# A change to a kernel

A Trainium2 kernel in Tile. Each change is traced through the code before it is run; then its result is given, and at the end why.

## The inputs

From the reference program:

~~~python
kernel_name = 'mk_xattn_ffn_d1_seqx_r2_36c7b2'
~~~

The reference program's inputs, by name, type and shape:

~~~text
x: float32 [32, 100, 512]
ctx_1024: float32 [32, 722, 512]
L0_xattn_WQ: float32 [512, 512]
L0_xattn_WK: float32 [512, 512]
L0_xattn_WV: float32 [512, 512]
L0_xattn_Wfc: float32 [512, 512]
L0_xattn_bfc: float32 [512]
L0_ffn_gate_w: float32 [16, 512]
L0_ffn_Wg: float32 [16, 1024, 512]
L0_ffn_Wu: float32 [16, 1024, 512]
L0_ffn_Wd: float32 [16, 512, 1024]
L0_ffn_Ws_g: float32 [1024, 512]
L0_ffn_Ws_u: float32 [1024, 512]
L0_ffn_Ws_d: float32 [512, 1024]
~~~

## The kernel

This version passes the check below.

~~~python
from contextlib import ExitStack, nullcontext
import concourse.bass as bass
import concourse.tile as tile
from concourse import mybir
from concourse._compat import with_exitstack
F32 = mybir.dt.float32
FR = mybir.dt.float32r
U32 = mybir.dt.uint32
AF = mybir.ActivationFunctionType
ALU = mybir.AluOpType
AX = mybir.AxisListType
PSUM = bass.MemoryType.PSUM
B, S, D, H, DK = 32, 100, 512, 16, 32
T = B * S
NE, CAP, FF = 16, 12, 1024
NC4 = D // 128
NFC = FF // 128
NSB = 8
SB = T // NSB
TCKW = dict(schedule_with_timeline_sim=True)
FB = dict(x1=6, xn=2, g=2, h=2)
KVB = [2, 2, 3, 3, 3, 3, 3, 3, 3]
KSTART = [sum(KVB[:j]) for j in range(len(KVB))]
KMAX = 384
KS = 1
FC_AT = 9
BUF = dict(cr=4, raw=6, cx=8, x=5, v=2, kk=2, kt=3, vt=2, q=3, p=5, pt=5, y=2, pj=2, sc=1, tr=2)
GROUPS = [3, 2, 2, 3, 3, 3, 3, 3, 3]
GMAX = 384
NSLOT = B * CAP
NST = NSLOT // 128
EPS = 1e-5
NEG = -3.0e38
ISCALE = 1.0 / (DK ** 0.5)
def f32(ap):
    return ap.bitcast(F32)
class Env:
    pass
def mm3(nc, out, terms, first=True, last=True, by_term=False):
    seq = [(t, p) for p in ((0, 0), (0, 1), (1, 0)) for t in terms]
    if by_term:
        seq = [(t, p) for t in terms for p in ((0, 0), (0, 1), (1, 0))]
    n = len(seq)
    for i, (t, (a, b)) in enumerate(seq):
        r = nc.tensor.matmul(out, t[0][a], t[1][b],
                             start=(first and i == 0), stop=(last and i == n - 1))
    return r.ins
def attention(tc, K, F):
    nc = tc.nc
    with ExitStack() as ctx, ExitStack() as kvctx:
        def pool(name, bufs, stack=ctx, **kw):
            return stack.enter_context(tc.tile_pool(name=name, bufs=bufs, **kw))
        wqp = pool("a_wq", 1)
        xn1 = pool("a_xn1", 1)
        ktp = pool("a_kt", BUF["kt"])
        qp = pool("a_q", BUF["q"])
        cst = pool("a_c", 1)
        stp = pool("a_st", 3)
        vp = pool("a_v", BUF["v"])
        pp = pool("a_p", BUF["p"])
        ptp = pool("a_pt", BUF["pt"])
        yp = pool("a_y", BUF["y"])
        wvp = pool("a_wv", 1, kvctx, side="right")
        vtp = pool("a_vt", BUF["vt"], kvctx, side="right")
        raw = pool("a_raw", BUF["raw"], kvctx, side="right")
        wkp = pool("a_wk", 1, kvctx, side="right")
        kkp = pool("a_kk", BUF["kk"], kvctx, side="right")
        crp = pool("a_cr", BUF["cr"], kvctx, side="right")
        cxp = pool("a_cx", BUF["cx"], kvctx, side="right")
        xp = pool("a_x", BUF["x"], kvctx, side="right")
        xnp = [pool("a_xn0", 1, kvctx, side="right"), xn1]
        scctx = ctx.enter_context(ExitStack())
        ps_kv = pool("a_kv", BUF["pj"], space=PSUM)
        ps_sc = pool("a_sc", BUF["sc"], scctx, space=PSUM, side="right")
        ps_ms = pool("a_ms", BUF["tr"], space=PSUM)
        mask = cst.tile([S, S], F32, name="mask")
        WH, WL = [], []
        for w, wpool in enumerate((wkp, wvp, wqp)):
            WH.append(wpool.tile([128, NC4, D], FR, name=f"wh{w}"))
            WL.append(wpool.tile([128, NC4, D], FR, name=f"wl{w}"))
        nsb = K.nsb
        def split(hi, lo, src, eng=None):
            nc.scalar.copy(hi, src)
            (eng or nc.vector).tensor_tensor(lo, src, f32(hi), ALU.subtract)
        def load_w(w, dk):
            r = raw.tile([128, D], F32, name="raw")
            nc.sync.dma_start(r, K.wA[w, :, dk, :])
            return r
        def split_w(w, dk, r):
            split(WH[w][:, dk, :], WL[w][:, dk, :], r)
        def load_wc(w, c):
            r = raw.tile([128, D], F32, name="raw")
            nc.sync.dma_start(r.rearrange("p (d n) -> p d n", d=NC4),
                              K.wA[w, :, :, c * 128:(c + 1) * 128])
            return r
        def split_wc(w, c, r, eng=None):
            cs = slice(c * 128, (c + 1) * 128)
            split(WH[w][:, :, cs], WL[w][:, :, cs], r.rearrange("p (d n) -> p d n", d=NC4), eng)
        cur = {}
        def ctx_load(j, d):
            t0, n = KSTART[j] * 128, KVB[j] * 128
            cr = crp.tile([128, KMAX], F32, name="cr")
            nc.sync.dma_start(cr[:, 0:n], K.ctxT[d, :, t0:t0 + n])
            cur["cr", j, d] = cr
        def ctx_split(j, d, eng=nc.gpsimd):
            n = KVB[j] * 128
            cr = cur.pop(("cr", j, d))
            h = cxp.tile([128, KMAX], FR, name="cxh")
            l = cxp.tile([128, KMAX], FR, name="cxl")
            nc.scalar.copy(h[:, 0:n], cr[:, 0:n])
            eng.tensor_tensor(l[:, 0:n], cr[:, 0:n], f32(h[:, 0:n]), ALU.subtract)
            cur.setdefault(("ch", j), []).append(h)
            cur.setdefault(("cl", j), []).append(l)
        def x_load(sb, b):
            if b == 0:
                cur["xh", sb] = xnp[sb % 2].tile([128, NC4, SB], FR, name="xnh")
                cur["xl", sb] = xnp[sb % 2].tile([128, NC4, SB], FR, name="xnl")
            xt = xp.tile([S, D], F32, name="xt")
            r0 = (sb * 4 + b) * S
            nc.sync.dma_start(xt, K.x[r0:r0 + S, :])
            cur["x", sb, b] = xt
        def x_stats(sb, b):
            st = stp.tile([S, 6], F32, name="bst")
            mv = stp.tile([S, 2], F32, name="mv")
            rs = stp.tile([S, 1], F32, name="rs")
            nc.vector.bn_stats(st, cur["x", sb, b])
            nc.vector.bn_aggr(mv, st)
            nc.gpsimd.tensor_scalar(rs, mv[:, 1:2], EPS, None, ALU.add)
            nc.gpsimd.tensor_tensor(rs, rs, K.nhalf[0:S, 0:1], ALU.pow)
            cur["mv", sb, b] = mv, rs
        def x_norm(sb, b):
            xt = cur["x", sb, b]
            mv, rs = cur["mv", sb, b]
            nc.vector.tensor_scalar(xt, xt, mv[:, 0:1], rs, ALU.subtract, ALU.mult)
        def x_turn(sb, b):
            xt = cur["x", sb, b]
            tp = ps_ms.tile([128, NC4, 128], F32, name="ms")
            for dk in range(NC4):
                nc.tensor.transpose(tp[:, dk, 0:S], xt[:, dk * 128:(dk + 1) * 128],
                                    K.ident[0:S, 0:S])
            cs = slice(b * S, (b + 1) * S)
            split(cur["xh", sb][:, :, cs], cur["xl", sb][:, :, cs], tp[:, :, 0:S])
        def vproj(j, i):
            ps = ps_kv.tile([128, D], F32, name="kv")
            cs = slice(i * 128, (i + 1) * 128)
            ch, cl = cur["ch", j], cur["cl", j]
            mm3(nc, ps, [((ch[d][:, cs], cl[d][:, cs]),
                          (WH[1][:, d, :], WL[1][:, d, :])) for d in range(NC4)],
                by_term=(j == 0))
            return ps
        def vkeep(j, i, ps):
            v = vtp.tile([128, D], F32, name="vt")
            nc.scalar.copy(v, ps)
            t0 = (KSTART[j] + i) * 128
            nc.sync.dma_start(K.vD[t0:t0 + 128, :], v)
        def kproj(j, c):
            n = KVB[j] * 128
            cs = slice(c * 128, (c + 1) * 128)
            ch, cl = cur["ch", j], cur["cl", j]
            pk = ps_kv.tile([128, D], F32, name="kv")
            mm3(nc, pk[:, 0:n], [((WH[0][:, d, cs], WL[0][:, d, cs]),
                                  (ch[d][:, 0:n], cl[d][:, 0:n])) for d in range(NC4)],
                by_term=(j == 0))
            return pk
        def kkeep(j, c, pk):
            t0, n = KSTART[j] * 128, KVB[j] * 128
            kk = kkp.tile([128, KMAX], F32, name="kk")
            nc.scalar.copy(kk[:, 0:n], pk[:, 0:n])
            nc.sync.dma_start(K.kD[:, c, t0:t0 + n], kk[:, 0:n])
        def kload(u):
            sb, c = divmod(u, NC4)
            kt = ktp.tile([128, SB], F32, name="kt")
            nc.sync.dma_start(kt, K.kD[:, c, sb * SB:(sb + 1) * SB])
            cur["k", u] = kt
        def vload(sb):
            v = vp.tile([S, 4, D], F32, name="v")
            nc.sync.dma_start(v, K.vD[sb * SB:(sb + 1) * SB, :].rearrange("(b s) d -> s b d", b=4))
            for b in range(4):
                cur["v", sb, b] = v[:, b, :]
        def qproj(u):
            sb, c = divmod(u, NC4)
            cs = slice(c * 128, (c + 1) * 128)
            nh, nl = cur["xh", sb], cur["xl", sb]
            pq = ps_kv.tile([128, D], F32, name="kv")
            mm3(nc, pq[:, 0:SB], [((WH[2][:, d, cs], WL[2][:, d, cs]),
                                   (nh[:, d, :], nl[:, d, :])) for d in range(NC4)])
            return pq
        def qkeep(u, pq):
            q = qp.tile([128, SB], F32, name="q")
            nc.scalar.copy(q, pq[:, 0:SB])
            cur["q", u] = q
        def scores(u):
            q, kt = cur["q", u], cur["k", u]
            sc = ps_sc.tile([S, 4, D], F32, name="sc")
            for b in range(4):
                cs = slice(b * S, (b + 1) * S)
                for h in range(4):
                    rows = slice(32 * h, 32 * h + 32)
                    nc.tensor.matmul(sc[:, h, cs], q[rows, cs], kt[rows, cs], start=True, stop=True)
            cur["sc", u] = sc
        def sm_max(u, hb):
            sc = cur["sc", u]
            p = pp.tile([S, 2, 4, S], F32, name="p")
            mx = stp.tile([S, 8], F32, name="mx")
            for bb in range(2):
                b = hb * 2 + bb
                cs = slice(b * S, (b + 1) * S)
                for h in range(4):
                    nc.vector.tensor_tensor_reduce(
                        out=p[:, bb, h, :], in0=sc[:, h, cs], in1=mask, scale=ISCALE,
                        scalar=NEG, op0=ALU.add, op1=ALU.max,
                        accum_out=mx[:, bb * 4 + h:bb * 4 + h + 1])
            pv = p.rearrange("p b h k -> p (b h) k")
            cur["p", u, hb] = p, pv, mx
        def sm_sub(u, hb):
            p, pv, mx = cur["p", u, hb]
            nc.gpsimd.tensor_tensor(pv, pv, mx[:, :, None].to_broadcast([S, 8, S]), ALU.subtract)
        def sm_exp(u, hb):
            pv = cur["p", u, hb][1]
            nc.scalar.activation(pv, pv, AF.Exp)
        def sm_sum(u, hb):
            p, pv, mx = cur["p", u, hb]
            sm = stp.tile([S, 8], F32, name="sm")
            nc.vector.tensor_reduce(sm, pv, AX.X, ALU.add)
            nc.vector.reciprocal(sm, sm)
            cur["sm", u, hb] = sm
        def sm_mul(u, hb):
            pv, sm = cur["p", u, hb][1], cur["sm", u, hb]
            nc.gpsimd.tensor_tensor(pv, pv, sm[:, :, None].to_broadcast([S, 8, S]), ALU.mult)
        def p_turn(u, b):
            p = cur["p", u, b // 2][0]
            tp = ps_ms.tile([128, NC4, 128], F32, name="ms")
            for h in range(4):
                nc.tensor.transpose(tp[0:S, h, 0:S], p[:, b % 2, h, :], K.ident[0:S, 0:S])
            cur["tp", u, b] = tp
        def p_keep(u, b):
            pt = ptp.tile([S, 4, S], F32, name="pt")
            nc.scalar.copy(pt, cur["tp", u, b][0:S, :, 0:S])
            cur["pt", u, b] = pt
        def values(u):
            sb, c = divmod(u, NC4)
            ys = ps_ms.tile([128, NC4, 128], F32, name="ms")
            for b in range(4):
                pt, v = cur["pt", u, b], cur["v", sb, b]
                for h in range(4):
                    d0 = c * 128 + 32 * h
                    nc.tensor.matmul(ys[32 * h:32 * h + 32, b, 0:S], v[:, d0:d0 + 32],
                                     pt[:, h, :], start=True, stop=True)
            cur["y", u] = ys
        def y_keep(u):
            sb, c = divmod(u, NC4)
            y = yp.tile([128, SB], F32, name="y")
            nc.scalar.copy(y.rearrange("p (b s) -> p b s", b=4), cur["y", u][:, :, 0:S])
            q = nc.scalar if u == nsb * NC4 - 1 else nc.sync
            q.dma_start(K.yD[c, :, sb * SB:(sb + 1) * SB], y)
        NU = nsb * NC4
        blocks = range(2, len(KVB))
        def prologue():
            nc.gpsimd.dma_start(mask, K.mask)
            wk = [load_wc(0, 0)]
            for d in range(NC4):
                ctx_load(0, d)
            wk += [load_wc(0, c) for c in range(1, NC4)]
            wv = [load_w(1, 0), load_w(1, 1)]
            split_wc(0, 0, wk[0])
            for d in range(NC4):
                ctx_split(0, d, nc.vector)
            wv.append(load_w(1, 2))
            for b in range(2):
                x_load(0, b)
            p0 = kproj(0, 0)
            split_wc(0, 1, wk[1])
            wv.append(load_w(1, 3))
            kkeep(0, 0, p0)
            p0 = kproj(0, 1)
            split_wc(0, 2, wk[2])
            split_wc(0, 3, wk[3])
            for b in range(2, 4):
                x_load(0, b)
            for d in range(NC4):
                ctx_load(1, d)
            wq = [load_wc(2, 0), load_wc(2, 1)]
            kkeep(0, 1, p0)
            p0 = kproj(0, 2)
            split_w(1, 0, wv[0])
            split_w(1, 1, wv[1])
            kkeep(0, 2, p0)
            p0 = kproj(0, 3)
            split_w(1, 2, wv[2])
            x_stats(0, 0)
            split_w(1, 3, wv[3])
            wq += [load_wc(2, 2), load_wc(2, 3)]
            kkeep(0, 3, p0)
            p0 = vproj(0, 0)
            x_norm(0, 0)
            x_stats(0, 1)
            x_stats(0, 2)
            x_norm(0, 1)
            x_stats(0, 3)
            for d in range(NC4):
                ctx_split(1, d, nc.vector)
            x_norm(0, 2)
            x_norm(0, 3)
            vkeep(0, 0, p0)
            p0 = vproj(0, 1)
            split_wc(2, 0, wq[0])
            for d in range(NC4):
                ctx_load(2, d)
            x_load(1, 0)
            vkeep(0, 1, p0)
            for c in range(NC4):
                kkeep(1, c, kproj(1, c))
                if c == 0:
                    for b in range(4):
                        x_turn(0, b)
                if c:
                    split_wc(2, c, wq[c], nc.gpsimd)
                    ctx_split(2, c - 1)
                else:
                    kload(0)
            ctx_load(3, 0)
            vkeep(1, 0, vproj(1, 0))
        with tc.manual_schedule():
            prologue()
            for u in range(NU):
                sb, c = divmod(u, NC4)
                mine, a, back = u < NU, u - 1, u - 2
                a = a if a >= 0 else None
                back = back if back >= 0 else None
                j, ck = divmod(u - KS, NC4)
                j += 2
                kv = mine and j in blocks
                vv = kv and ck < KVB[j]
                jn, d = divmod(u + NC4 - KS, NC4)
                jn += 2
                jl, dl = divmod(u + NC4 + 2 - KS, NC4)
                jl += 2
                xs = mine and sb + 1 < nsb
                end = u - (NU - 3)
                if mine:
                    if u > 0:
                        kload(u)
                    if jl in blocks and (jl, dl) != (3, 0):
                        ctx_load(jl, dl)
                    sn, bn = divmod(u + 5, NC4)
                    if sn < nsb:
                        x_load(sn, bn)
                if FC_AT <= u < FC_AT + NC4:
                    fr = load_w(3, u - FC_AT)
                if u == FC_AT + NC4:
                    F.load_consts()
                if end == 0:
                    F.chunk_load()
                    F.chunk_load()
                if end == 1:
                    pr.add(0)
                    pr.stats(0)
                    pr.rsqrt(0)
                if end == 2:
                    pr.add(2)
                    pr.stats(2)
                    pr.rsqrt(1)
                    pr.store(0)
                if a is not None:
                    scores(a)
                if u - 3 >= 0:
                    y_keep(u - 3)
                if a is not None:
                    sm_max(a, 0)
                    sm_sub(a, 0)
                    sm_max(a, 1)
                    sm_sub(a, 1)
                if end == 0:
                    pr.bias(0)
                if end == 1:
                    pr.bias(1)
                if end == 2:
                    pr.rsqrt(2)
                if mine:
                    qkeep(u, qproj(u))
                if a is not None:
                    sm_exp(a, 0)
                if end == 0:
                    pr.split_y(0)
                if back is not None:
                    p_turn(back, 0)
                    p_turn(back, 1)
                    p_keep(back, 0)
                    p_keep(back, 1)
                if xs:
                    x_stats(sb + 1, c)
                if end == 0:
                    pr.split_y(1)
                if end == 2:
                    pr.norm(1)
                if a is not None:
                    sm_exp(a, 1)
                    sm_sum(a, 0)
                    sm_mul(a, 0)
                if kv:
                    kkeep(j, ck, kproj(j, ck))
                if end == 1:
                    pr.fc(1)
                    pr.norm(0)
                    F.chunk_split(0, 0)
                if end == 2:
                    pr.turn(0)
                    pr.norm(2)
                if mine and c == 1:
                    vload(sb)
                if back is not None:
                    p_turn(back, 2)
                    p_turn(back, 3)
                    p_keep(back, 2)
                    p_keep(back, 3)
                if xs:
                    x_norm(sb + 1, c)
                if a is not None:
                    sm_sum(a, 1)
                    sm_mul(a, 1)
                if end == 0:
                    pr.split_y(2)
                if end == 1:
                    pr.bias(2, nc.vector)
                    pr.add(1)
                    pr.stats(1)
                if mine and jn in blocks:
                    ctx_split(jn, d)
                if FC_AT <= u < FC_AT + NC4:
                    F.fc_split(u - FC_AT, fr)
                if u == 0:
                    vkeep(1, 1, vproj(1, 1))
                if vv:
                    vkeep(j, ck, vproj(j, ck))
                if xs:
                    x_turn(sb + 1, c)
                if end == 0:
                    pr.fc(0)
                if end == 1:
                    pr.fc(2)
                if end == 2:
                    F.chunk_split(0, 1)
                    pr.turn(1)
                if back is not None:
                    values(back)
                if end == -1:
                    kvctx.close()
                    F.open_first()
                    pr = F.prep(0, lambda: ps_kv.tile([128, D], F32, name="kv"),
                                lambda: ps_ms.tile([128, NC4, 128], F32, name="ms"))
                    pr.load_y()
                    for i in range(pr.nt):
                        pr.load_x(i)
            last = NU - 1
            pr.store(1)
            scores(last)
            y_keep(last - 2)
            for hb in range(2):
                sm_max(last, hb)
                sm_sub(last, hb)
            for b in range(4):
                p_turn(last - 1, b)
                p_keep(last - 1, b)
            pr.turn(2)
            values(last - 1)
            for hb in range(2):
                sm_exp(last, hb)
                sm_sum(last, hb)
                sm_mul(last, hb)
                if hb == 0:
                    y_keep(last - 1)
                    pr.logits()
                    F.chunk_split(0, 2)
            pr.store(2)
            F.chunk_split(1)
            scctx.close()
            F.open_gu()
            F.begin(pr.done())
            pr.tokens()
            for b in range(4):
                p_turn(last, b)
                p_keep(last, b)
            F.begun()
            values(last)
            y_keep(last)
class FeedForward:
    def __init__(self, tc, K, top):
        self.tc, self.K, self.nc = tc, K, tc.nc
        self.starts = [sum(GROUPS[:g]) for g in range(len(GROUPS))]
        self.sw, self.raws, self.asked, self.nxt = {}, {}, 0, 0
        self.pend = None
        self.scat = {}
        def pool(name, bufs):
            return top.enter_context(tc.tile_pool(name=name, bufs=bufs, side="right"))
        wfp = pool("f_wf", 1)
        self.wfh = wfp.tile([128, NC4, D], FR, name="wfh")
        self.wfl = wfp.tile([128, NC4, D], FR, name="wfl")
        self.bfc = wfp.tile([128, D], F32, name="bfc")
        self.base = wfp.tile([128, 4], F32, name="base")
        self.gr = wfp.tile([128, NC4, NE], F32, name="gr")
        self.gw = wfp.tile([128, NC4, 64], FR, name="gw")
        self.LG = wfp.tile([128, T // 128, NE], F32, name="LG")
        self.stacks = [top.enter_context(ExitStack()) for _ in range(3)]
    def load_consts(self):
        nc, K, gw, gr = self.nc, self.K, self.gw, self.gr
        nc.sync.dma_start(self.bfc, K.bfc)
        nc.sync.dma_start(self.base, K.base)
        nc.sync.dma_start(gr, K.gwT)
        nc.gpsimd.memset(f32(gw), 0.0)
        nc.scalar.copy(gw[:, :, 0:NE], gr)
        nc.vector.tensor_tensor(gw[:, :, 32:32 + NE], gr, f32(gw[:, :, 0:NE]), ALU.subtract)
    def fc_split(self, d, r):
        nc = self.nc
        nc.scalar.copy(self.wfh[:, d, :], r)
        nc.vector.tensor_tensor(self.wfl[:, d, :], r, f32(self.wfh[:, d, :]), ALU.subtract)
    def pool(self, k, name, bufs, **kw):
        return self.stacks[k].enter_context(
            self.tc.tile_pool(name=name, bufs=bufs, reuse_waits="tile", **kw))
    def open_first(self):
        def pool(name, bufs):
            return self.pool(0, name, bufs, side="right")
        self.stp = pool("f_st", 4)
        self.bigp = pool("f_big", 2)
        self.yp = pool("f_y", 1)
        self.rawp = pool("f_raw", 2)
        self.x1p = pool("f_x1", FB["x1"])
        self.xnp = pool("f_xn", FB["xn"])
        self.wp = [pool("f_w0", 1), pool("f_w1", 1)]
        self.xtp = [pool("f_xt0", 1)]
        self.gp = pool("f_g", FB["g"])
        self.hp = pool("f_h", FB["h"])
    def open_gu(self):
        self.ps_gu = self.pool(1, "f_gu", 3, space=PSUM, side="right")
    def open_rest(self):
        def pool(name, bufs, **kw):
            return self.pool(2, name, bufs, **kw)
        self.wp += [pool(f"f_w{f}", 1) for f in range(2, NFC)]
        self.xtp.append(pool("f_xt1", 1))
        self.cst = pool("f_c", 1)
        self.ps_m = pool("f_m", 2, space=PSUM)
        self.ps_dn = pool("f_dn", 3, space=PSUM)
    def xt_tiles(self):
        p = self.xtp[self.nxt % 2]
        self.nxt += 1
        return (p.tile([128, NC4, GMAX], FR, name="xh"), p.tile([128, NC4, GMAX], FR, name="xl"))
    def chunk_load(self):
        n = self.asked
        if n < NFC * (self.K.ne + 1):
            self.raws[n] = self.rawp.tile([128, 3 * D], F32, name="wraw")
            self.nc.sync.dma_start(self.raws[n], self.K.wE[n // NFC, n % NFC])
            self.asked += 1
    def chunk_split(self, n, part=None):
        nc, f = self.nc, n % NFC
        if n not in self.sw:
            hl = self.wp[f].tile([128, 2, 3 * D], FR, name=f"whl{f}")
            self.sw[n] = hl[:, 0, :], hl[:, 1, :]
        h, l = self.sw[n]
        r = self.raws[n]
        cs = slice(0, 3 * D) if part is None else slice(part * D, (part + 1) * D)
        nc.scalar.copy(h[:, cs], r[:, cs])
        nc.vector.tensor_tensor(l[:, cs], r[:, cs], f32(h[:, cs]), ALU.subtract)
        if part in (None, 2):
            self.chunk_load()
    def prep(self, g, pm=None, pt=None):
        if pm is None:
            pm = lambda: self.ps_m.tile([128, D], F32, name="m")
            pt = lambda: pm().rearrange("p (c t) -> p c t", c=NC4)
        return Prep(self, g, pm, pt)
    def gate_up(self, n, xh, xl, nt):
        return self.hidden(nt, *self.gate_up_mm(n, xh, xl, nt))
    def gate_up_mm(self, n, xh, xl, nt):
        nc, t = self.nc, nt * 128
        wh, wl = self.sw[n]
        pg = self.ps_gu.tile([128, D], F32, name="gu")
        pu = self.ps_gu.tile([128, D], F32, name="gu")
        for o, p in ((0, pg), (D, pu)):
            mm3(nc, p[:, 0:t], [((wh[:, o + d * 128:o + d * 128 + 128],
                                  wl[:, o + d * 128:o + d * 128 + 128]),
                                 (xh[:, d, 0:t], xl[:, d, 0:t])) for d in range(NC4)])
        return pg, pu, wh, wl
    def hidden(self, nt, pg, pu, wh, wl):
        nc, t = self.nc, nt * 128
        g = self.gp.tile([128, GMAX], F32, name="g")
        nc.scalar.activation(g[:, 0:t], pg[:, 0:t], AF.Gelu)
        nc.vector.tensor_tensor(g[:, 0:t], g[:, 0:t], pu[:, 0:t], ALU.mult)
        hh = self.hp.tile([128, GMAX], FR, name="hh")
        hl = self.hp.tile([128, GMAX], FR, name="hl")
        nc.scalar.copy(hh[:, 0:t], g[:, 0:t])
        nc.vector.tensor_tensor(hl[:, 0:t], g[:, 0:t], f32(hh[:, 0:t]), ALU.subtract)
        return hh, hl, wh, wl
    def down(self):
        if not self.pend:
            return
        acc, f, nt, sink, (hh, hl, wh, wl) = self.pend
        self.pend = None
        for i in range(nt):
            cs = slice(i * 128, (i + 1) * 128)
            if f == 0:
                acc.append(self.ps_dn.tile([128, D], F32, name="dn"))
            mm3(self.nc, acc[i], [((hh[:, cs], hl[:, cs]), (wh[:, 2 * D:], wl[:, 2 * D:]))],
                first=(f == 0), last=(f == NFC - 1))
            if f == NFC - 1:
                sink(i, acc[i])
    def begin(self, ready):
        self.ready = {0: ready}
        xh, xl, x1s = ready
        self.started = self.gate_up_mm(0, xh, xl, GROUPS[0])
    def begun(self):
        self.started = self.hidden(GROUPS[0], *self.started)
    def job(self, e, xh, xl, nt, sink, mid, post):
        acc = []
        for f in range(NFC):
            if self.started:
                parts, self.started = self.started, None
            else:
                parts = self.gate_up(e * NFC + f, xh, xl, nt)
            for p in mid.get(f, []):
                p()
            self.down()
            self.pend = acc, f, nt, sink, parts
            for p in post.get(f, []):
                p()
    def run(self):
        self.open_rest()
        ng = len(GROUPS)
        for g, nt in enumerate(GROUPS):
            mid, post = {}, {}
            def at(d, f, *calls):
                d.setdefault(f, []).extend(calls)
            if g == 0:
                for f in range(NFC - 2):
                    at(post, f, lambda f=f: self.chunk_split(f + 2))
            if g + 1 < ng:
                p = self.prep(g + 1)
                at(post, 0, p.load_y, *[lambda i=i: p.load_x(i) for i in range(p.nt)])
                at(post, 1, *[lambda i=i: p.bias(i) for i in range(p.nt)])
                at(post, 1, p.split_y)
                for i in range(p.nt):
                    at(mid, 2 + i, lambda p=p, i=i: p.fc(i))
                    at(post, 2 + i, lambda p=p, i=i: p.ln(i))
                    at(post, 3 + i, lambda p=p, i=i: p.store(i))
                    at(mid, 4 + i, lambda p=p, i=i: p.turn(i))
                at(mid, 7, p.logits)
                at(post, 7, p.tokens)
            if g == ng - 1:
                r = Route(self)
                at(mid, 0, lambda: r.turn(0, 12))
                at(mid, 1, lambda: r.turn(12, 12), lambda: r.turn(24, 1))
                at(post, 1, r.load)
                at(post, 2, *[lambda j=j: r.top(j) for j in range(4)], r.exchange)
                at(mid, 4, r.slots)
                at(post, 4, lambda: self.gather(0, r))
                for i in range(NST):
                    at(mid, 7, lambda i=i: self.gturn(0, i))
                for f in range(1, NFC):
                    at(post, f, lambda f=f: self.chunk_split(NFC + f - 1))
            xh, xl, x1s = self.ready.pop(g)
            self.job(0, xh, xl, nt, self.shared_sink(self.starts[g], x1s), mid, post)
            if g + 1 < ng:
                self.ready[g + 1] = p.done()
            if g + 2 == ng:
                Route.softmax(self)
        self.route = r
        for e in range(self.K.ne):
            mid, post = {}, {}
            if e + 1 < self.K.ne:
                at(post, 0, lambda: self.gather(e + 1, r))
                for i in range(NST):
                    at(mid, 3 + i, lambda i=i: self.gturn(e + 1, i))
                at(post, 0, lambda: self.chunk_split(NFC * (e + 2) - 1))
                for f in range(1, NFC):
                    at(post, f, lambda f=f: self.chunk_split(NFC * (e + 2) + f - 1))
            else:
                at(post, 0, lambda: self.chunk_split(NFC * (e + 2) - 1))
            xh, xl = self.xg
            self.job(e + 1, xh, xl, NST, self.expert_sink(e), mid, post)
        self.down()
    def shared_sink(self, t0, x1s):
        def sink(i, ps):
            self.nc.vector.tensor_tensor(x1s[i], ps, x1s[i], ALU.add)
            self.nc.sync.dma_start(self.K.out[(t0 + i) * 128:(t0 + i + 1) * 128, :], x1s[i])
        return sink
    def gather(self, e, r):
        nc = self.nc
        self.gx = self.bigp.tile([128, NST, D], F32, name="big")
        for j in range(NST):
            i = e * NST + j
            nc.gpsimd.indirect_dma_start(
                out=self.gx[:, j, :], out_offset=None, in_=self.K.xn,
                in_offset=bass.IndirectOffsetOnAxis(ap=r.isl[:, i:i + 1], axis=0))
    def gturn(self, e, j):
        nc = self.nc
        if j == 0:
            self.xg = self.xt_tiles()
        xh, xl = self.xg
        tp = self.ps_m.tile([128, D], F32, name="m")
        for d in range(NC4):
            nc.tensor.transpose(tp[:, d * 128:(d + 1) * 128],
                                self.gx[:, j, d * 128:(d + 1) * 128], self.K.ident)
        tv = tp.rearrange("p (c t) -> p c t", c=NC4)
        cs = slice(j * 128, (j + 1) * 128)
        nc.scalar.copy(xh[:, :, cs], tv)
        nc.vector.tensor_tensor(xl[:, :, cs], tv, f32(xh[:, :, cs]), ALU.subtract)
    def expert_sink(self, e):
        nc, tc, scat, r = self.nc, self.tc, self.scat, self.route
        def sink(j, ps):
            i = e * NST + j
            o = self.x1p.tile([128, D], F32, name="x1")
            nc.scalar.activation(o, ps, AF.Copy, scale=r.wsl[:, i:i + 1])
            ins = nc.gpsimd.indirect_dma_start(
                out=self.K.out, out_offset=bass.IndirectOffsetOnAxis(ap=r.isl[:, i:i + 1], axis=0),
                in_=o, in_offset=None, compute_op=ALU.add).ins
            for x in scat.get(e, []):
                tc.declare_no_dep(ins, x, reason="one expert's slots are different tokens")
            for x in scat.get(e - 1, []):
                tc.add_manual_dep(ins, x.name, mybir.DependencyInfo(
                    mybir.DependencyClass.Sync, mybir.DependencyReason.DATA))
            scat.setdefault(e, []).append(ins)
        return sink
class Prep:
    def __init__(self, F, g, pm, pt):
        self.F, self.pm, self.pt = F, pm, pt
        self.t0, self.nt = F.starts[g], GROUPS[g]
        self.xb, self.ps, self.mv, self.xn = {}, {}, {}, {}
        self.xh = None
    def load_y(self):
        F, n, t0 = self.F, self.nt * 128, self.t0
        self.yr = F.bigp.tile([128, NC4, GMAX], F32, name="big")
        F.nc.sync.dma_start(self.yr[:, :, 0:n],
                            F.K.yD[:, :, t0 * 128:t0 * 128 + n].rearrange("c p t -> p c t"))
    def split_y(self, i=None):
        nc, yr, n = self.F.nc, self.yr, self.nt * 128
        if not i:
            self.yh = self.F.yp.tile([128, NC4, GMAX], FR, name="yh")
            self.yl = self.F.yp.tile([128, NC4, GMAX], FR, name="yl")
        cs = slice(0, n) if i is None else slice(i * 128, (i + 1) * 128)
        nc.scalar.copy(self.yh[:, :, cs], yr[:, :, cs])
        nc.vector.tensor_tensor(self.yl[:, :, cs], yr[:, :, cs], f32(self.yh[:, :, cs]), ALU.subtract)
    def rows(self, i):
        return slice((self.t0 + i) * 128, (self.t0 + i + 1) * 128)
    def load_x(self, i):
        self.xb[i] = self.F.x1p.tile([128, D], F32, name="x1")
        self.F.nc.sync.dma_start(self.xb[i], self.F.K.x[self.rows(i), :])
    def bias(self, i, eng=None):
        (eng or self.F.nc.gpsimd).tensor_tensor(self.xb[i], self.xb[i], self.F.bfc, ALU.add)
    def fc(self, i):
        F, cs = self.F, slice(i * 128, (i + 1) * 128)
        self.ps[i] = self.pm()
        mm3(F.nc, self.ps[i], [((self.yh[:, d, cs], self.yl[:, d, cs]),
                                (F.wfh[:, d, :], F.wfl[:, d, :])) for d in range(NC4)])
    def add(self, i):
        self.F.nc.vector.tensor_tensor(self.xb[i], self.ps.pop(i), self.xb[i], ALU.add)
    def stats(self, i):
        F, nc = self.F, self.F.nc
        st = F.stp.tile([128, 6], F32, name="bst")
        mv = F.stp.tile([128, 2], F32, name="mv")
        nc.vector.bn_stats(st, self.xb[i])
        nc.vector.bn_aggr(mv, st)
        self.mv[i] = mv
    def rsqrt(self, i):
        F, nc = self.F, self.F.nc
        rs = F.stp.tile([128, 1], F32, name="rs")
        nc.gpsimd.tensor_scalar(rs, self.mv[i][:, 1:2], EPS, None, ALU.add)
        nc.gpsimd.tensor_tensor(rs, rs, F.K.nhalf[:, 0:1], ALU.pow)
        self.mv[i] = self.mv[i], rs
    def norm(self, i):
        F, nc = self.F, self.F.nc
        mv, rs = self.mv[i]
        xn = F.xnp.tile([128, D], F32, name="xn")
        nc.vector.tensor_scalar(xn, self.xb[i], mv[:, 0:1], rs, ALU.subtract, ALU.mult)
        self.xn[i] = xn
    def ln(self, i):
        self.add(i)
        self.stats(i)
        self.rsqrt(i)
        self.norm(i)
    def store(self, i):
        self.F.nc.sync.dma_start(self.F.K.xn[self.rows(i), :], self.xn[i])
    def turn(self, i):
        F, nc, cs = self.F, self.F.nc, slice(i * 128, (i + 1) * 128)
        if self.xh is None:
            self.xh, self.xl = F.xt_tiles()
        tv = self.pt()
        for d in range(NC4):
            nc.tensor.transpose(tv[:, d, :], self.xn[i][:, d * 128:(d + 1) * 128], F.K.ident)
        nc.scalar.copy(self.xh[:, :, cs], tv)
        nc.vector.tensor_tensor(self.xl[:, :, cs], tv, f32(self.xh[:, :, cs]), ALU.subtract)
    def logits(self):
        F, nc, n = self.F, self.F.nc, self.nt * 128
        lg = self.pm()
        for t, xx in enumerate((self.xh, self.xl)):
            for d in range(NC4):
                nc.tensor.matmul(lg[0:64, 0:n], F.gw[:, d, :], xx[:, d, 0:n],
                                 start=(t == 0 and d == 0), stop=(t == 1 and d == NC4 - 1))
        lt = F.yp.tile([NE, D], F32, name="so")
        nc.scalar.copy(lt[:, 0:n], lg[32:32 + NE, 0:n])
        nc.vector.tensor_tensor(lt[:, 0:n], lt[:, 0:n], lg[0:NE, 0:n], ALU.add)
        self.lt = lt
    def tokens(self):
        F, nc, nt, t0 = self.F, self.F.nc, self.nt, self.t0
        tk = self.pm()
        for i in range(nt):
            nc.tensor.transpose(tk[:, i * NE:(i + 1) * NE], self.lt[:, i * 128:(i + 1) * 128],
                                F.K.ident[0:NE, 0:NE])
        nc.vector.tensor_copy(F.LG[:, t0:t0 + nt, :],
                              tk[:, 0:nt * NE].rearrange("p (i e) -> p i e", e=NE))
    def done(self):
        return self.xh, self.xl, [self.xb[i] for i in range(self.nt)]
class Route:
    def __init__(self, F):
        self.F, self.nc = F, F.nc
    @staticmethod
    def softmax(F):
        nc, LG, NT = F.nc, F.LG, T // 128
        sm = F.cst.tile([128, 2, NT], F32, name="rsm")
        nc.vector.tensor_reduce(sm[:, 0], LG, AX.X, ALU.max)
        nc.vector.tensor_tensor(LG, LG, sm[:, 0, :, None].to_broadcast([128, NT, NE]), ALU.subtract)
        nc.scalar.activation(LG, LG, AF.Exp)
        nc.vector.tensor_reduce(sm[:, 1], LG, AX.X, ALU.add)
        nc.vector.reciprocal(sm[:, 1], sm[:, 1])
        nc.vector.tensor_tensor(LG, LG, sm[:, 1, :, None].to_broadcast([128, NT, NE]), ALU.mult)
    def turn(self, b0, nb):
        F, nc = self.F, self.nc
        so = F.bigp.tile([128, NC4, GMAX], F32, name="big").rearrange("p c t -> p (c t)")
        for t0 in range(0, nb, 4):
            nt = min(4, nb - t0)
            tb = F.ps_m.tile([128, D], F32, name="m")
            for i in range(nt):
                nc.tensor.transpose(tb[0:NE, i * 128:(i + 1) * 128], F.LG[:, b0 + t0 + i, :],
                                    F.K.ident)
            nc.vector.tensor_copy(so[0:NE, t0 * 128:(t0 + nt) * 128], tb[0:NE, 0:nt * 128])
        nc.sync.dma_start(F.K.sD[:, b0 * 128:(b0 + nb) * 128], so[0:NE, 0:nb * 128])
    def load(self):
        F, nc = self.F, self.nc
        sc = F.bigp.tile([128, NC4, GMAX], F32, name="big")
        self.sv, self.s2 = sc[:, :, 0:S], sc[:, :, S:2 * S]
        nc.sync.dma_start(self.sv, F.K.sD.rearrange("e (b t) -> (e b) t", t=S)
                          .rearrange("(p j) t -> p j t", j=4))
        self.v8 = F.cst.tile([128, 4, 16], F32, name="v8")
        self.i8 = F.cst.tile([128, 4, 16], U32, name="i8")
    def top(self, j):
        nc, v8, i8, sv, s2 = self.nc, self.v8, self.i8, self.sv, self.s2
        nc.vector.max(v8[:, j, 0:8], sv[:, j, :])
        nc.vector.max_index(i8[:, j, 0:8], v8[:, j, 0:8], sv[:, j, :])
        nc.vector.match_replace(s2[:, j, :], v8[:, j, 0:8], sv[:, j, :], -1.0)
        nc.vector.max(v8[:, j, 8:16], s2[:, j, :])
        nc.vector.max_index(i8[:, j, 8:16], v8[:, j, 8:16], s2[:, j, :])
    def exchange(self):
        F, nc = self.F, self.nc
        pk = F.cst.tile([128, 2, 4, CAP], F32, name="pk")
        nc.vector.tensor_copy(pk[:, 0], self.v8[:, :, 0:CAP])
        nc.vector.tensor_copy(pk[:, 1], self.i8[:, :, 0:CAP])
        nc.vector.tensor_tensor(pk[:, 1], pk[:, 1],
                                F.base[:, :, None].to_broadcast([128, 4, CAP]), ALU.add)
        nc.sync.dma_start(F.K.rD.rearrange("t (p s) -> p t s", p=128),
                          pk.rearrange("p t j c -> p t (j c)"))
        self.rr = F.cst.tile([NE * NST, 2, 128], F32, name="rr")
        nc.sync.dma_start(self.rr, F.K.rD.rearrange("t (i l) -> i t l", l=128))
    def slots(self):
        F, nc, n = self.F, self.nc, NE * NST
        ps = F.ps_m.tile([128, D], F32, name="m")
        for t in range(2):
            nc.tensor.transpose(ps[:, t * n:(t + 1) * n], self.rr[:, t, :], F.K.ident[0:n, 0:n])
        self.wsl = F.cst.tile([128, n], F32, name="wsl")
        self.isl = F.cst.tile([128, n], U32, name="isl")
        nc.vector.tensor_copy(self.wsl, ps[:, 0:n])
        nc.vector.tensor_copy(self.isl, ps[:, n:2 * n])
@with_exitstack
def tile_kernel(ctx, tc, x, ctxT, wA, wE, bfc, gwT, ident, mask, base, out):
    nc = tc.nc
    K = Env()
    K.nsb, K.ne = NSB, NE
    K.x, K.ctxT, K.wA, K.wE, K.bfc, K.gwT, K.mask, K.base, K.out = \
        x, ctxT, wA, wE, bfc, gwT, mask, base, out
    dram = ctx.enter_context(tc.tile_pool(name="dram", bufs=1, space=bass.MemoryType.DRAM))
    K.kD = dram.tile([128, NC4, T], F32, name="kD")
    K.vD = dram.tile([T, D], F32, name="vD")
    K.yD = dram.tile([NC4, 128, T], F32, name="yD")
    K.xn = dram.tile([T, D], F32, name="xnD")
    K.sD = dram.tile([NE, T], F32, name="sD")
    K.rD = dram.tile([2, NE * NSLOT], F32, name="rD")
    top = ctx.enter_context(tc.tile_pool(name="top", bufs=1))
    K.ident = top.tile([128, 128], F32, name="ident")
    K.nhalf = top.tile([128, 4], F32, name="nhalf")
    nc.scalar.dma_start(K.ident, ident)
    nc.vector.memset(K.nhalf, -0.5)
    F = FeedForward(tc, K, ctx)
    attention(tc, K, F)
    E = mybir.EngineType
    with tc.manual_schedule(engines={E.PE, E.Activation, E.DVE, E.SP}):
        F.run()
def kernel(**inputs):
    import numpy as np
    import concourse.bacc as bacc
    from concourse.bass_utils import run_bass_kernel_spmd
    g = {k: np.asarray(v) for k, v in inputs.items()}
    a, m = "L0_xattn_", "L0_ffn_"
    def kxm(w):
        return w.T.reshape(NC4, 128, -1).transpose(1, 0, 2)
    def chunks(wg, wu, wd):
        parts = []
        for w in (wg, wu):
            t = w.reshape(NFC, 128, NC4, 128).transpose(0, 3, 2, 1)
            parts.append(t.reshape(NFC, 128, D))
        parts.append(wd.T.reshape(NFC, 128, D))
        return np.concatenate(parts, axis=2)
    wE = [chunks(g[m + "Ws_g"], g[m + "Ws_u"], g[m + "Ws_d"])]
    for e in range(NE):
        wE.append(chunks(g[m + "Wg"][e], g[m + "Wu"][e], g[m + "Wd"][e]))
    ctx = g["ctx_1024"][:, :S]
    rows = np.arange(128)[:, None] * 4 + np.arange(4)[None, :]
    arrays = {
        "x": g["x"].reshape(T, D),
        "ctxT": ctx.reshape(T, NC4, 128).transpose(1, 2, 0),
        "wA": np.stack([kxm(g[a + n]) for n in ("WK", "WV", "WQ", "Wfc")]),
        "wE": np.stack(wE),
        "bfc": np.broadcast_to(g[a + "bfc"], (128, D)),
        "gwT": kxm(g[m + "gate_w"]),
        "ident": np.eye(128, dtype=np.float32),
        "mask": np.where(np.tril(np.ones((S, S), bool)), 0.0, -1e30).astype(np.float32),
        "base": ((rows % B) * S).astype(np.float32),
    }
    arrays = {k: np.ascontiguousarray(v) for k, v in arrays.items()}
    nc = bacc.Bacc("TRN2", target_bir_lowering=False, num_devices=1)
    args = [nc.dram_tensor(k, list(v.shape), F32, kind="ExternalInput").ap() for k, v in arrays.items()]
    args.append(nc.dram_tensor("out_0_dram", [T, D], F32, kind="ExternalOutput").ap())
    with tile.TileContext(nc, **TCKW) as tc:
        tile_kernel(tc, *args)
    r = run_bass_kernel_spmd(nc, [arrays], core_ids=[0])
    return r.results[0]["out_0_dram"].reshape(B, S, D)
~~~

## The check

Each version is built for the chip and then run in the instruction-level simulator with its race detector on. The run must end, and the outputs must be finite and agree with the reference within bounds. A version can fail by a data race, a semaphore race, a deadlock, NaN or inf, wrong values, a read of memory that it has not written, or a refusal by the build. The simulator fills memory that was never written with NaN and refuses most reads of bytes that still belong to an earlier tile. Tile gives a tile its slot at its first write; tiles of one tag take their slots in the order in which the code first writes them, while other ready work may be reordered; a deadlock over slots is found when the kernel is built.

## Change 1, to the kernel above

~~~diff
--- before.py
+++ after.py
@@ -25,7 +25,7 @@
 KS = 1
 FC_AT = 9
 BUF = dict(cr=4, raw=6, cx=8, x=5, v=2, kk=2, kt=3, vt=2, q=3, p=5, pt=5, y=2, pj=2, sc=1, tr=2)
-GROUPS = [3, 2, 2, 3, 3, 3, 3, 3, 3]
+GROUPS = [3, 2, 3, 3, 3, 3, 3, 3, 2]
 GMAX = 384
 NSLOT = B * CAP
 NST = NSLOT // 128
@@ -488,7 +488,7 @@
         self.tc, self.K, self.nc = tc, K, tc.nc
         self.starts = [sum(GROUPS[:g]) for g in range(len(GROUPS))]
         self.sw, self.raws, self.asked, self.nxt = {}, {}, 0, 0
-        self.pend = None
+        self.pend = self.late = None
         self.scat = {}
         def pool(name, bufs):
             return top.enter_context(tc.tile_pool(name=name, bufs=bufs, side="right"))
@@ -545,9 +545,10 @@
         return (p.tile([128, NC4, GMAX], FR, name="xh"), p.tile([128, NC4, GMAX], FR, name="xl"))
     def chunk_load(self):
         n = self.asked
-        if n < NFC * (self.K.ne + 1):
+        if n < NFC * (self.K.ne + 2):
             self.raws[n] = self.rawp.tile([128, 3 * D], F32, name="wraw")
-            self.nc.sync.dma_start(self.raws[n], self.K.wE[n // NFC, n % NFC])
+            e = n // NFC % (self.K.ne + 1)
+            self.nc.sync.dma_start(self.raws[n], self.K.wE[e, n % NFC])
             self.asked += 1
     def chunk_split(self, n, part=None):
         nc, f = self.nc, n % NFC
@@ -622,58 +623,80 @@
                 p()
     def run(self):
         self.open_rest()
-        ng = len(GROUPS)
-        for g, nt in enumerate(GROUPS):
+        ng = len(GROUPS) - 1
+        def at(d, f, *calls):
+            d.setdefault(f, []).extend(calls)
+        for g in range(ng):
             mid, post = {}, {}
-            def at(d, f, *calls):
-                d.setdefault(f, []).extend(calls)
             if g == 0:
                 for f in range(NFC - 2):
                     at(post, f, lambda f=f: self.chunk_split(f + 2))
             if g + 1 < ng:
                 p = self.prep(g + 1)
-                at(post, 0, p.load_y, *[lambda i=i: p.load_x(i) for i in range(p.nt)])
-                at(post, 1, *[lambda i=i: p.bias(i) for i in range(p.nt)])
-                at(post, 1, p.split_y)
+                z = 0
+                if g + 2 == ng:
+                    z = 2
+                    q = Late(self, ng)
+                    at(post, 0, q.split_y)
+                    at(mid, 1, lambda: q.fc(0))
+                    at(mid, 2, lambda: q.fc(1))
+                    for i in range(q.nt):
+                        at(post, 1 + i, lambda q=q, i=i: q.ln(i))
+                        at(post, 2 + i, lambda q=q, i=i: q.store(i))
+                        at(mid, 3 + i, lambda q=q, i=i: q.turn(i))
+                    at(mid, 5, q.logits)
+                    at(post, 5, q.tokens)
+                at(post, z, p.load_y, *[lambda i=i: p.load_x(i) for i in range(p.nt)])
+                at(post, z + 1, *[lambda i=i: p.bias(i) for i in range(p.nt)])
+                at(post, z + 1, p.split_y)
                 for i in range(p.nt):
-                    at(mid, 2 + i, lambda p=p, i=i: p.fc(i))
-                    at(post, 2 + i, lambda p=p, i=i: p.ln(i))
-                    at(post, 3 + i, lambda p=p, i=i: p.store(i))
-                    at(mid, 4 + i, lambda p=p, i=i: p.turn(i))
-                at(mid, 7, p.logits)
-                at(post, 7, p.tokens)
+                    f = z + 2 + i
+                    at(mid, f, lambda p=p, i=i: p.fc(i))
+                    at(post, f, lambda p=p, i=i: p.ln(i))
+                    at(post, min(f + 1, 7), lambda p=p, i=i: p.store(i))
+                    at(mid, min(f + 2, 7), lambda p=p, i=i: p.turn(i))
+                if z == 0:
+                    at(mid, 7, p.logits)
+                    at(post, 7, p.tokens)
+            if g + 3 == ng:
+                q = Late(self, ng)
+                at(post, 6, q.load_y)
+                at(post, 7, q.bias)
             if g == ng - 1:
-                r = Route(self)
-                at(mid, 0, lambda: r.turn(0, 12))
-                at(mid, 1, lambda: r.turn(12, 12), lambda: r.turn(24, 1))
-                at(post, 1, r.load)
-                at(post, 2, *[lambda j=j: r.top(j) for j in range(4)], r.exchange)
-                at(mid, 4, r.slots)
-                at(post, 4, lambda: self.gather(0, r))
+                r = self.route = Route(self)
+                at(mid, 0, p.logits)
+                at(post, 0, p.tokens, lambda: Route.softmax(self))
+                at(mid, 1, lambda: r.turn(0, 12))
+                at(mid, 2, lambda: r.turn(12, 12), lambda: r.turn(24, 1))
+                at(post, 2, r.load)
+                at(post, 3, *[lambda j=j: r.top(j) for j in range(4)], r.exchange)
+                at(mid, 5, r.slots)
+                at(post, 5, lambda: self.gather(0, r))
                 for i in range(NST):
                     at(mid, 7, lambda i=i: self.gturn(0, i))
                 for f in range(1, NFC):
                     at(post, f, lambda f=f: self.chunk_split(NFC + f - 1))
             xh, xl, x1s = self.ready.pop(g)
-            self.job(0, xh, xl, nt, self.shared_sink(self.starts[g], x1s), mid, post)
+            self.job(0, xh, xl, GROUPS[g], self.shared_sink(self.starts[g], x1s), mid, post)
             if g + 1 < ng:
                 self.ready[g + 1] = p.done()
-            if g + 2 == ng:
-                Route.softmax(self)
-        self.route = r
         for e in range(self.K.ne):
             mid, post = {}, {}
             if e + 1 < self.K.ne:
                 at(post, 0, lambda: self.gather(e + 1, r))
                 for i in range(NST):
                     at(mid, 3 + i, lambda i=i: self.gturn(e + 1, i))
-                at(post, 0, lambda: self.chunk_split(NFC * (e + 2) - 1))
-                for f in range(1, NFC):
-                    at(post, f, lambda f=f: self.chunk_split(NFC * (e + 2) + f - 1))
             else:
-                at(post, 0, lambda: self.chunk_split(NFC * (e + 2) - 1))
+                at(post, 0, self.late.load)
+            at(post, 0, lambda: self.chunk_split(NFC * (e + 2) - 1))
+            for f in range(1, NFC):
+                at(post, f, lambda f=f: self.chunk_split(NFC * (e + 2) + f - 1))
             xh, xl = self.xg
             self.job(e + 1, xh, xl, NST, self.expert_sink(e), mid, post)
+        q, ne = self.late, self.K.ne
+        xh, xl = self.xg
+        self.job(ne + 1, xh, xl, q.nt, q.sink, {},
+                 {0: [lambda: self.chunk_split(NFC * (ne + 2) - 1)], 5: [q.load_out]})
         self.down()
     def shared_sink(self, t0, x1s):
         def sink(i, ps):
@@ -806,6 +829,48 @@
                               tk[:, 0:nt * NE].rearrange("p (i e) -> p i e", e=NE))
     def done(self):
         return self.xh, self.xl, [self.xb[i] for i in range(self.nt)]
+class Late(Prep):
+    def __init__(self, F, g):
+        if F.late is None:
+            F.late = self
+            m = lambda: F.ps_m.tile([128, D], F32, name="m")
+            super().__init__(F, g, m, lambda: m().rearrange("p (c t) -> p c t", c=NC4))
+        else:
+            self.__dict__ = F.late.__dict__
+    def load_y(self):
+        F = self.F
+        super().load_y()
+        x = F.bigp.tile([128, NC4, GMAX], F32, name="big").rearrange("p c t -> p (c t)")
+        for i in range(self.nt):
+            self.xb[i] = x[:, i * D:(i + 1) * D]
+            F.nc.sync.dma_start(self.xb[i], F.K.x[self.rows(i), :])
+    def bias(self):
+        for i in range(self.nt):
+            super().bias(i)
+    def store(self, i):
+        super().store(i)
+        self.F.nc.sync.dma_start(self.F.K.out[self.rows(i), :], self.xb[i])
+    def tokens(self):
+        super().tokens()
+        n = self.nt * 128
+        for k, t in enumerate((self.xh, self.xl)):
+            self.F.nc.sync.dma_start(self.F.K.xT[k], f32(t[:, :, 0:n]))
+    def load(self):
+        F, n = self.F, self.nt * 128
+        F.xg = F.xt_tiles()
+        for k, t in enumerate(F.xg):
+            F.nc.sync.dma_start(f32(t[:, :, 0:n]), F.K.xT[k])
+    def load_out(self):
+        F = self.F
+        self.o = []
+        for i in range(self.nt):
+            o = F.x1p.tile([128, D], F32, name="x1")
+            F.nc.sync.dma_start(o, F.K.out[self.rows(i), :])
+            self.o.append(o)
+    def sink(self, i, ps):
+        F = self.F
+        F.nc.vector.tensor_tensor(self.o[i], ps, self.o[i], ALU.add)
+        F.nc.sync.dma_start(F.K.out[self.rows(i), :], self.o[i])
 class Route:
     def __init__(self, F):
         self.F, self.nc = F, F.nc
@@ -877,6 +942,7 @@
     K.vD = dram.tile([T, D], F32, name="vD")
     K.yD = dram.tile([NC4, 128, T], F32, name="yD")
     K.xn = dram.tile([T, D], F32, name="xnD")
+    K.xT = dram.tile([2, 128, NC4, GROUPS[-1] * 128], F32, name="xTD")
     K.sD = dram.tile([NE, T], F32, name="sD")
     K.rD = dram.tile([2, NE * NSLOT], F32, name="rD")
     top = ctx.enter_context(tc.tile_pool(name="top", bufs=1))
~~~

### Trace

1. The hunks in order:
   - `GROUPS` becomes [3,2,3,3,3,3,3,3,2], sum 25.
   - `self.late` is added.
   - `chunk_load` runs to 8·18 = 144 chunks, with the expert index taken modulo 17.
   - `run` handles groups 0..7. Group 8 becomes `Late`, prepared in jobs 5 and 6. Routing moves later inside job 7, and a final job 17 is added.
   - `Late` uses tags `big`, `yh`/`yl`, `m`, `xn`, `so`, `x1` and `xh`/`xl`, plus DRAM `K.xT` and `K.out`.
   - `K.xT` is [2,128,4,256].

2. Shapes. The starts are 0,3,5,8,11,14,17,20,23. Group 8 covers rows 2944..3199, which is the end of T = 3200. `big` flattened is 4·384 = 1536 columns, and two 512-column slices fit. `f32(t[:, :, 0:n])` is [128,4,256], equal to `K.xT[k]`. Attention uses only group 0, still 3.

3. Object state. The first `Late` stores itself and runs `Prep.__init__`. The second takes `F.late.__dict__`, so `yr` and `xb` from job 5 are visible in job 6. `Late.bias()` takes no index and is called with none. `q.fc(0)` and `q.fc(1)` cover nt = 2.

4. `big`, two slots. Job 5 post 0 takes one for p6's y, finished by `split_y` at post 1. Post 6 takes q.yr and then x, filling both. In job 6, q.yr is last read at post 0, and p7.yr takes that slot at post 2. x is last read by the `out` store of post 3. Job 7's `r.turn` calls begin at mid 1. Closed.

5. `yh`/`yl`, one slot. q writes at job 6 post 0 and is read at mid 1 and mid 2. p7 writes at post 3. `xn`, two slots: q0 at post 1, q1 at post 2, p0 at post 4, p1 at post 5, p2 at post 6. q0's readers are store at post 2 and turn at mid 3. q1's are store at post 3 and turn at mid 4. p0's are store at post 5 and turn at mid 6. Each precedes its reuse.

6. `x1`, six slots. Job 6 holds three for group 6. p7 takes three at post 2, after group 5's sink ran in job 6's first `down`. q uses none here. Closed.

7. `xt_tiles`. Preps 0..6 take pools 0,1,0,1,0,1,0. q takes pool 1 at job 6 mid 3, where group 5 is finished. p7's `turn(0)` at mid 6 then takes pool 0, yet job 6 still reads its own pool 0 tile in the f = 7 `gate_up`. Does this lock?
   - The ACT copy into the new xh must wait for PE's f = 7 matmuls.
   - PE before them: turn(0) transposes, fc(2), down(5).
   - turn(0) and fc(2) need two `m` slots. The earlier ones are freed by `q.tokens` and `ln(1)` at post 5, ahead on DVE.
   - down(5) needs hidden(5), ahead on ACT and DVE.
   - pg7 and pu7 need `gu` slots freed by the f = 5 multiply and the f = 6 Gelu, both issued before the blocked copy, since `gate_up` precedes `mid`.

   PE therefore reaches f = 7 without the blocked copy, the old tile is released, and the copy goes on. It costs a stall but makes no cycle.

8. At job 6 mid 7, turn(1) and turn(2) need `m` slots. turn(0)'s slot is freed once its copy and subtract run. fc(2)'s is freed by ln(2), behind that subtract on DVE. Both wait only for the f = 7 gate_up matmuls, which are earlier on PE. No cycle.

9. Order of p7. fc is at mid 4,5,6; ln at post 4,5,6; turn at mid 6,7,7; store at post 5,6,7. `p.done()` follows the job, so `ready[7]` holds written tiles. `p.logits` at job 7 mid 0 and `p.tokens` at post 0 precede the softmax in the same list. q.tokens filled LG[:,23:25] at job 6 post 5. All 25 columns are written before the softmax. `so` has one slot: q.lt ends at job 6 post 5 and p7.lt starts in job 7.

10. Routing in job 7: turns at mid 1 and 2, load at post 2, top and exchange at post 3, slots at mid 5, gather at post 5, gturn at mid 7. The last `K.xn` stores are in job 6, including q's rows, and gather follows them. gturn(0) takes pool 1, whose q tiles are last read by the `K.xT` stores.

11. Weights. Job 7 splits chunks 8..14. Expert 0 splits 15, then 16..22. Expert 15 splits 135, then 136..142. The late job splits 143 at post 0, after its first `down` used chunk 135 from the same slot. Each f−1 slot is refilled at post f, after `down` of f−1. 136//8 = 17, 17 mod 17 = 0, the shared weights. The load count stops at 144.

12. Late reload. `gturn` takes pool 1 for expert 0 and alternates, so expert 15 has pool 0. `late.load` takes pool 1, last read by expert 14. `F.xg` is replaced after job 16 took its local xh and xl. The loaded bits are the already rounded FR values. `f32(...)` on the SBUF side makes the DMA cast-free, as SP requires.

13. `K.out`. Late rows get x1 at job 6 post 2 and 3, before any scatter. Expert 15's three scatters are issued in the late job's first `down`, and `load_out` comes at post 5. Which waits cover it? The Trainium skill's DMA page says DMAs through one queue are not ordered without a completion wait, so issue order alone does not put the load after the scatters. Tile records the read after writes of `K.out`. The concern is `declare_no_dep` among the three scatters together with `add_manual_dep` for each scatter of e−1. That pairing would be needed if the history kept only the newest full write, in which case the load would wait for scatter 2 alone. Reused `x1` slots do not help: the two o tiles can take expert 14's. How the history treats several overlapping writers is not shown. Those declarations name scatter pairs only, so on the printed lines its reads depend at least on the newest of the writes.

14. Late sink. `self.o` is set at post 5, and the sink runs in the final `down`. The add has one PSUM input and writes SBUF. Late rows become x1 + experts + shared FFN, the correct sum. `dn` needs two of three banks, free after the expert sinks.

15. Weighing. Shapes, chunk numbers and slots close. The early p7 turn is a stall only, because the f = 7 matmuls sit ahead of every blocked user on PE. The riskiest access is `F.nc.sync.dma_start(o, F.K.out[self.rows(i), :])` after the unordered sibling scatters. It is likely closed by Tile's tracked read-after-write on `K.out`. If that tracking kept only the last scatter, the load would wait for that one alone. The forecast is a pass, with that reservation.

Verdict before the run: it passes the check (chance of passing: 66 in 100).

### Result

The version passed the check.

## Why change 1 passed

A near version deadlocked:

~~~text
DeadlockException: Deadlock detected!
Tile m_9082 (needed by I-9083, InstMatmult from kernel.py::826) is waiting for a slot of tag 'm' (without tag= or offset=, a tile's tag is its name) of pool 'f_m' (bufs=2); all of that tag's slots are held by m_9047, m_9060.
If the tiles on a line above must be live at the same time, raise bufs= for their tag or give some of them another tag.
  line 993, in kernel: with tile.TileContext(nc, **TCKW) as tc:
~~~

From that version to this one:

~~~diff
--- before.py
+++ after.py
@@ -651,9 +651,9 @@
                 at(post, z + 1, p.split_y)
                 for i in range(p.nt):
-                    f = min(z + 2 + i, 5)
+                    f = z + 2 + i
                     at(mid, f, lambda p=p, i=i: p.fc(i))
                     at(post, f, lambda p=p, i=i: p.ln(i))
-                    at(post, f + 1, lambda p=p, i=i: p.store(i))
-                    at(mid, f + 2, lambda p=p, i=i: p.turn(i))
+                    at(post, min(f + 1, 7), lambda p=p, i=i: p.store(i))
+                    at(mid, min(f + 2, 7), lambda p=p, i=i: p.turn(i))
                 if z == 0:
                     at(mid, 7, p.logits)
~~~

The tightest place is slot use of the two-slot tag `m` at f = 5 of job 6, which prepares both `q` and the three-tile group 7. The passing line `f = z + 2 + i` puts `p.fc` at mid 4, 5, 6. At mid 5, `q.logits` and `p.fc(1)` take slots, and `logits` frees its own at once. `q.tokens` then heads post 5 with one slot free.

In the near version `min(z + 2 + i, 5)` gives 4, 5, 5. `p.fc(1)` and `p.fc(2)` both run at mid 5 and hold both slots until their `add` in `ln`. But `q.tokens` was appended to post 5 first: its transpose needs an `m` slot, and its `tensor_copy` precedes both adds in DVE's manual order. That is a cycle. The message names an `InstMatmult` at line 826, which by the printed hunk headers is the `transpose` in `tokens`. The holders m_9047 and m_9060 are likely `fc(1)` and `fc(2)`.

The `min(f + 2, 7)` clamp keeps `turn(2)` inside the job: 6 + 2 is 8, and `mid.get(f, [])` would never call entry 8 (not run). `store(2)` and `turn(1)` fall at 7 without a clamp.

The rule comes from the code's order, `bufs=2` and the message. The build found the cycle, so no program reached a chip.

The trace in hindsight. The forecast was right; Step 7 came closest to the deciding place: it counts the two `m` slots for `turn(0)` and `fc(2)` and says the earlier ones are "freed by `q.tokens` and `ln(1)` at post 5". It never asks whether `q.tokens` can get its own slot ahead of `ln(1)`, which is exactly what the near version broke. Step 9's schedule, fc 4,5,6, supplies the answer: only `fc(1)` is held there. Step 13's doubt about `load_out` after the scatters declared free of order among themselves rested on tracking code not printed. The pass, with the race detector on, shows no such race in the simulator and settles nothing about the chip. That steps 7 and 8 make no cycle is also borne out by the build; the stall itself is not shown.

To carry over. When two preparations share a two-slot PSUM tag under manual order, list the tag's tiles for each step in call order, and check that each new tile has a slot whose release comes earlier on the releasing engine.
